# A change to a kernel

A Trainium2 kernel in raw Bass. Each change is traced through the code before it is run; then its result is given, and at the end why.

## The inputs

From the reference program:

~~~python
kernel_name = 'mk_dlrm_tower_d1_rec_r8_0c4159'
~~~

The reference program's inputs, by name, type and shape:

~~~text
dense_ctx: float32 [2048, 16]
ids: int32 [2048, 39]
tbl_0: float32 [12500, 16]
tbl_1: float32 [1000, 16]
tbl_2: float32 [12500, 16]
tbl_3: float32 [1000, 16]
tbl_4: float32 [1000, 16]
tbl_5: float32 [1250, 16]
tbl_6: float32 [1000, 16]
tbl_7: float32 [1000, 16]
tbl_8: float32 [1250, 16]
tbl_9: float32 [1000, 16]
tbl_10: float32 [1250, 16]
tbl_11: float32 [125000, 16]
tbl_12: float32 [1000, 16]
tbl_13: float32 [125000, 16]
tbl_14: float32 [12500, 16]
tbl_15: float32 [125000, 16]
tbl_16: float32 [12500, 16]
tbl_17: float32 [125000, 16]
tbl_18: float32 [12500, 16]
tbl_19: float32 [12500, 16]
tbl_20: float32 [12500, 16]
tbl_21: float32 [1000, 16]
tbl_22: float32 [125000, 16]
tbl_23: float32 [12500, 16]
tbl_24: float32 [1250, 16]
tbl_25: float32 [12500, 16]
tbl_26: float32 [1000, 16]
tbl_27: float32 [125000, 16]
tbl_28: float32 [125000, 16]
tbl_29: float32 [1000, 16]
tbl_30: float32 [1000, 16]
tbl_31: float32 [125000, 16]
tbl_32: float32 [1000, 16]
tbl_33: float32 [125000, 16]
tbl_34: float32 [1000, 16]
tbl_35: float32 [1250, 16]
tbl_36: float32 [12500, 16]
tbl_37: float32 [12500, 16]
tbl_38: float32 [1000, 16]
W_top1: float32 [272, 512]
b_top1: float32 [512]
W_top2: float32 [512, 256]
b_top2: float32 [256]
W_top3: float32 [256, 1]
L0_rec_W0: float32 [128, 1521]
L0_rec_W1: float32 [128, 4992]
~~~

## The kernel

This version passes the check below.

~~~python
from contextlib import ExitStack
import concourse.bass as bass
from concourse import mybir
ALU = mybir.AluOpType
ACT = mybir.ActivationFunctionType
F32 = mybir.dt.float32
F32R = mybir.dt.float32r
BF16 = mybir.dt.bfloat16
I32 = mybir.dt.int32
B, F, D, H = 2048, 39, 16, 128
K0, N1, N2 = 16, 512, 256
P = 128
TB = P
TILES = B // TB
COLS = 512
BB = COLS // D
BLOCKS = TB // BB
GB = P // D
GROUPS = BB // GB
SHIFTS = (F + 1) // 2
R = 3
KP = R * F
CH = -(-SHIFTS // R)
ENTRIES = (CH + 1) // 2
J = F + 1
TABLES = [f"tbl_{f}" for f in range(F)]
SLOTS = 2 * BLOCKS
PAIR = 2
S_IT = PAIR * SLOTS
TAIL = 12
ITERS = TILES // PAIR
OUT1_STEPS = 5
OUT1_J = 8
assert ENTRIES == 4 and CH * R >= SHIFTS and F % 2 == 1
def count(it, per, local):
    return it * per + local
def wait(eng, sem, value):
    if not isinstance(value, int) or value > 0:
        eng.wait_ge(sem, value)
def slots(eng, emit):
    for q in range(S_IT):
        emit(0, q)
    with eng.Fori(1, ITERS - 1, 1) as it:
        for q in range(S_IT):
            emit(it, q)
    for it in (ITERS - 1, ITERS):
        for q in range(S_IT if it < ITERS else TAIL):
            emit(it, q)
def stage(it, q, lag, every=2):
    local = (q - lag) // every
    if isinstance(it, int):
        n = it * (S_IT // every) + local
        return 0 <= n < TILES * SLOTS // every, local
    return True, local
def build(nc, dense_ctx, ids, tables, W_top1, b_top1, W_top2, b_top2, W_top3, W0, W1, out):
    with ExitStack() as ctx:
        def sb(name, shape, dt=F32):
            return ctx.enter_context(nc.sbuf_tensor(name, shape, dt))
        def ps(name, shape):
            return ctx.enter_context(nc.psum_tensor(name, shape, F32))
        def sem(name):
            return ctx.enter_context(nc.semaphore(name))
        idx = sb("idx", [P, 2, F], I32)
        emb = sb("emb", [P, 2, F, D])
        rest = sb("rest", [P, F, D])
        parts = sb("parts", [P, D, 3, F], BF16)
        embT = sb("embT", [P, 2, TB, D], BF16)
        opA = sb("opA", [P, 2, COLS])
        hi = sb("hi", [P, ENTRIES, 2, COLS], F32R)
        lo = sb("lo", [P, ENTRIES, 2, COLS], F32R)
        x1 = sb("x1", [P, 2, COLS])
        xTh = sb("xTh", [P, GROUPS, H], F32R)
        xTl = sb("xTl", [P, GROUPS, H], F32R)
        erow = sb("erow", [P, GROUPS, 2, J], F32R)
        diag = sb("diag", [P, GROUPS, GB, 2, J], F32R)
        gram = sb("gram", [P, 2, J, TB])
        w0h = sb("w0h", [P, CH, H], F32R)
        w0l = sb("w0l", [P, CH, H], F32R)
        w1T = sb("w1T", [P, F, H])
        wt1 = sb("wt1", [P, 2, N1])
        wt1d = sb("wt1d", [K0, N1])
        wt2 = sb("wt2", [P, N1 // P, N2])
        wt3 = sb("wt3", [P, N2 // P])
        bt1 = sb("bt1", [P, N1 // P])
        bt2 = sb("bt2", [P, N2 // P])
        pairs = sb("pairs", [P, CH * R, F])
        dense = sb("dense", [P, TILES, K0])
        denseT = sb("denseT", [K0, B])
        z1 = sb("z1", [P, TB])
        h1 = sb("h1", [P, N1 // P, TB])
        h2 = sb("h2", [P, N2 // P, TB])
        y = sb("y", [1, 2, TB])
        id32 = sb("id32", [P, P])
        id16 = sb("id16", [P, P], BF16)
        match = sb("match", [KP, F + SHIFTS + 1], BF16)
        pick = sb("pick", [KP, CH + 1, P], BF16)
        ring = [ps(f"ring{n}", [P, 2, COLS]) for n in range(2)]
        px = ps("px", [P, COLS])
        acc = ps("acc", [P, COLS])
        mid = ps("mid", [P, 2, COLS])
        mid16 = mid[:, :, :].bitcast(BF16)
        gflat = gram[:, :, :, :].rearrange("p a j b -> p (a j b)")
        raw1 = gflat[:, 0:H * F]
        rows = F + SHIFTS - 1
        base = J * TB
        w0r = gflat[:, base:base + rows * F]
        w0c = gflat[:, base + rows * F:base + 2 * rows * F]
        ids_in = [sem(f"ids_in{n}") for n in range(2)]
        gathered = [sem(f"gathered{n}") for n in range(2)]
        w0_in, w1_in, dense_in, mlp_in = sem("w0_in"), sem("w1_in"), sem("dense_in"), sem("mlp_in")
        consts, picks, ones_set = sem("consts"), sem("picks"), sem("ones_set")
        gather_open = sem("gather_open")
        pool_step = sem("pool_step")
        pairs_ready, pair_step = sem("pairs_ready"), sem("pair_step")
        turned = sem("turned")
        kept_act, kept_dve = sem("kept_act"), sem("kept_dve")
        top_ready, rest_ready, mid_ready, low_ready = sem("top_ready"), sem("rest_ready"), sem("mid_ready"), sem("low_ready")
        emb_turned, embT_act, embT_dve = sem("emb_turned"), sem("embT_act"), sem("embT_dve")
        picked, opA_ready, product, hi_ready, lo_ready = sem("picked"), sem("opA_ready"), sem("product"), sem("hi_ready"), sem("lo_ready")
        layer0, x1_ready, x1_turned = sem("layer0"), sem("x1_ready"), sem("x1_turned")
        xTh_ready, xTl_ready, erow_hi, erow_lo = sem("xTh_ready"), sem("xTl_ready"), sem("erow_hi"), sem("erow_lo")
        diag_in, gram_done, gram_kept = sem("diag_in"), sem("gram_done"), sem("gram_kept")
        out1_done, z1_ready, l1_done, h1_ready = sem("out1_done"), sem("z1_ready"), sem("l1_done"), sem("h1_ready")
        l2_done, h2_ready, l3_done, y_ready = sem("l2_done"), sem("h2_ready"), sem("l3_done"), sem("y_ready")
        stored = [sem(f"stored{n}") for n in range(2)]
        ids_t = ids.rearrange("(t p) f -> t p f", p=TB)
        out_t = out.rearrange("(t b) o -> t o b", b=TB)
        block = ctx.enter_context(nc.Block())
        @block.sync
        def _(sp):
            def load_ids(it, n):
                wait(sp, gathered[n], count(it, 16 * F, 0))
                src = ids_t[PAIR * it + n] if isinstance(it, int) else \
                    ids_t[bass.ds(PAIR * it + n, 1)].rearrange("a p f -> p (a f)")
                sp.dma_start(idx[:, n, :], src).then_inc(ids_in[n], 16)
            load_ids(0, 0)
            load_ids(0, 1)
            sp.dma_start(w0r[:, 0:F * F], W0).then_inc(w0_in, 16)
            sp.dma_start(w0r[:, F * F:rows * F], W0[:, 0:(rows - F) * F]).then_inc(w0_in, 16)
            sp.dma_start(raw1, W1).then_inc(w1_in, 16)
            sp.dma_start(dense[:, :, :], dense_ctx.rearrange("(t p) k -> p t k", p=TB)).then_inc(dense_in, 16)
            sp.dma_start(wt1[:, :, :], W_top1[0:2 * P, :].rearrange("(c p) n -> p c n", p=P)).then_inc(mlp_in, 16)
            sp.dma_start(wt1d[:, :], W_top1[2 * P:2 * P + K0, :]).then_inc(mlp_in, 16)
            sp.dma_start(wt2[:, :, :], W_top2.rearrange("(c p) n -> p c n", p=P)).then_inc(mlp_in, 16)
            sp.dma_start(wt3[:, :], W_top3.rearrange("(c p) n -> p (c n)", p=P), allow_slow_non_contiguous=True).then_inc(mlp_in, 16)
            sp.dma_start(bt1[:, :], b_top1.rearrange("(c p) -> p c", p=P), allow_slow_non_contiguous=True).then_inc(mlp_in, 16)
            sp.dma_start(bt2[:, :], b_top2.rearrange("(c p) -> p c", p=P), allow_slow_non_contiguous=True).then_inc(mlp_in, 16)
            def slot(it, q):
                there, k = stage(it, q, 3)
                if q % 2 and there:
                    if isinstance(it, int) and it == 0 and k == 0:
                        sp.wait_ge(ones_set, 3)
                    wait(sp, erow_hi, count(it, PAIR * BLOCKS, k + 1))
                    wait(sp, erow_lo, count(it, PAIR * BLOCKS, k + 1))
                    for b in range(GB):
                        at = slice(D * b, D * b + D)
                        sp.dma_start(diag[at, :, b, :, :].rearrange("p g a j -> p g (a j)").bitcast(F32),
                                     erow[at, :, :, :].rearrange("p g a j -> p g (a j)").bitcast(F32)).then_inc(diag_in, 16)
                if q in (4, 12):
                    n = q // 8
                    if not isinstance(it, int):
                        load_ids(it + 1, n)
                    elif it + 1 < ITERS:
                        load_ids(it + 1, n)
                there, t = stage(it, q, 19, SLOTS)
                if q % SLOTS == 3 and there:
                    wait(sp, y_ready, count(it, PAIR, t + 1))
                    dst = out_t[PAIR * it + t] if isinstance(it, int) else \
                        out_t[bass.ds(PAIR * it + t, 1)].rearrange("a o b -> (a o) b")
                    sp.dma_start(dst, y[:, t % 2, :]).then_inc(stored[t % 2], 16)
            slots(sp, slot)
            for n in range(2):
                sp.wait_ge(stored[n], 16 * TILES // 2)
        @block.gpsimd
        def _(pool):
            pool.memset(id32[:, :], 0.0).then_inc(pool_step, 1)
            pool.memset(id16[:, :], 0.0).then_inc(pool_step, 1)
            pool.memset(match[:, :], 0.0).then_inc(pool_step, 1)
            pool.wait_ge(pool_step, 3)
            for m in (id32, id16):
                pool.affine_select(out=m[:, :], in_=m[:, :], compare_op=ALU.not_equal, fill=1.0, base=0,
                                   pattern=[[-1, P]], channel_multiplier=1).then_inc(consts, 1)
            for n, m in enumerate((-1, 0, 1, 2)):
                pool.wait_ge(pool_step, 3 + n)
                pool.affine_select(out=match[:, :], in_=match[:, :], compare_op=ALU.not_equal, fill=1.0,
                                   base=-F * m, pattern=[[-1, F + SHIFTS + 1]],
                                   channel_multiplier=1).then_inc(pool_step, 1)
            pool.wait_ge(pool_step, 7)
            def gather(it, n):
                wait(pool, low_ready, count(it, PAIR, n - 1))
                wait(pool, ids_in[n], count(it, 16, 16))
                pool.sem_inc(gather_open, 1)
                for f in range(F):
                    pool.indirect_dma_start(
                        out=emb[:, n, f, :], out_offset=None, in_=tables[f],
                        in_offset=bass.IndirectOffsetOnAxis(ap=idx[:, n, f:f + 1], axis=0),
                    ).then_inc(gathered[n], 16)
            for n in range(PAIR):
                gather(0, n)
            with pool.Fori(1, ITERS, 1) as it:
                for n in range(PAIR):
                    gather(it, n)
        @block.scalar
        def _(act):
            def copy(dst, src):
                return act.activation(dst, src, ACT.Copy)
            def split_top(it, n, t):
                wait(act, gathered[n], count(it, 16 * F, 16 * F * (t // 2 + 1)))
                wait(act, emb_turned, count(it, PAIR, t))
                copy(parts[:, :, 0, :], emb[:, n, :, :].rearrange("p f d -> p d f")).then_inc(top_ready, 1)
            def split_mid(it, n, t):
                wait(act, rest_ready, count(it, PAIR, t + 1))
                copy(parts[:, :, 1, :], rest[:, :, :].rearrange("p f d -> p d f")).then_inc(mid_ready, 1)
            def keep_embT(it, n, t):
                wait(act, emb_turned, count(it, PAIR, t + 1))
                src = mid16[0:KP, 0, :].rearrange("p (d b) -> p b d", b=TB)
                copy(embT[0:KP, n, :, 0:D // 2], src).then_inc(embT_act, 1)
            act.wait_ge(turned, 1)
            copy(w0h[0:KP, :, :], mid[0:KP, :, :].rearrange("p a (c h) -> p (a c) h", h=H)[:, 0:CH, :]).then_inc(kept_act, 1)
            act.wait_ge(mlp_in, 16 * 6)
            split_top(0, 0, 0)
            split_mid(0, 0, 0)
            keep_embT(0, 0, 0)
            def slot(it, q):
                there, k = stage(it, q, 0)
                PB = PAIR * BLOCKS
                e0 = 2 * (q % 2)
                r = ENTRIES * k + e0
                if there and q % 2 == 0:
                    wait(act, picked, count(it, ENTRIES * PB, r + 1))
                    wait(act, product, count(it, ENTRIES * PB, ENTRIES * (k - 1)))
                    copy(opA[0:KP, k % 2, :], ring[0][0:KP, 0, :]).then_inc(opA_ready, 1)
                def high(e):
                    n = ENTRIES * k + e
                    wait(act, product, count(it, ENTRIES * PB, n + 1))
                    wait(act, layer0, count(it, ENTRIES * PB, n - ENTRIES + 1))
                    a = 1 if e == 0 else 0
                    copy(hi[0:KP, e, a:2, :], ring[e % 2][0:KP, a:2, :]).then_inc(hi_ready, 1)
                if there:
                    high(e0)
                split, t = stage(it, q, -SLOTS + 5, SLOTS)
                if q % SLOTS == 5 and split:
                    split_top(it, t % 2, t)
                def keep_gram(kg, half):
                    n = 2 * kg + half
                    wait(act, gram_done, count(it, 2 * PB, n + 1))
                    if kg % BLOCKS == 0 and half == 0:
                        wait(act, l1_done, count(it, PAIR, kg // BLOCKS - 1))
                    b0 = (kg % BLOCKS) * BB + half * 2 * GB
                    src = mid[:, :, 0:GB * J].rearrange("p a (b j) -> p j a b", j=J)
                    dst = gram[:, (kg // BLOCKS) % 2, :, b0:b0 + 2 * GB].rearrange("p j (a b) -> p j a b", a=2)
                    copy(dst, src).then_inc(gram_kept, 1)
                gb, kg = stage(it, q, 5)
                if q % 2 and gb:
                    keep_gram(kg, 1)
                if there:
                    high(e0 + 1)
                if q % SLOTS == 5 and split:
                    split_mid(it, t % 2, t)
                done, kx = stage(it, q, 2)
                if q % 2 == 0 and done:
                    wait(act, layer0, count(it, ENTRIES * PB, ENTRIES * (kx + 1)))
                    wait(act, x1_turned, count(it, PB, kx - 1))
                    copy(x1[:, kx % 2, :], px[:, :]).then_inc(x1_ready, 1)
                done, kx = stage(it, q, 3)
                if q % 2 and done:
                    wait(act, x1_turned, count(it, PB, kx + 1))
                    copy(erow[:, :, 0, 0:F], mid[:, 1, 0:GROUPS * J].rearrange("p (g j) -> p g j", j=J)[:, :, 0:F]).then_inc(erow_hi, 1)
                    copy(xTh[:, :, :], mid[:, 0, :].rearrange("p (g h) -> p g h", h=H)).then_inc(xTh_ready, 1)
                turn, t = stage(it, q, -SLOTS + 6, SLOTS)
                if q % SLOTS == 6 and turn:
                    keep_embT(it, t % 2, t)
                ga, kg = stage(it, q, 4)
                if q % 2 == 0 and ga:
                    keep_gram(kg, 0)
                there, t = stage(it, q, 16, SLOTS)
                if q % SLOTS == 0 and there:
                    wait(act, out1_done, count(it, PAIR, t + 1))
                    copy(z1[:, :], acc[:, 0:TB]).then_inc(z1_ready, 1)
                if q % SLOTS == 1 and there:
                    wait(act, l1_done, count(it, PAIR, t + 1))
                    for m in range(N1 // P):
                        op = act.activation(h1[:, m, :], acc[:, m * TB:(m + 1) * TB], ACT.Relu, bias=bt1[:, m:m + 1])
                    op.then_inc(h1_ready, 1)
                if q % SLOTS == 2 and there:
                    wait(act, l2_done, count(it, PAIR, t + 1))
                    for m in range(N2 // P):
                        op = act.activation(h2[:, m, :], acc[:, m * TB:(m + 1) * TB], ACT.Relu, bias=bt2[:, m:m + 1])
                    op.then_inc(h2_ready, 1)
                if q % SLOTS == 3 and there:
                    wait(act, l3_done, count(it, PAIR, t + 1))
                    wait(act, stored[t % 2], count(it, 16, 16 * (t // 2)))
                    copy(y[:, t % 2, :], acc[0:1, 0:TB]).then_inc(y_ready, 1)
            slots(act, slot)
        @block.vector
        def _(dve):
            def split_rest(it, n, t):
                wait(dve, top_ready, count(it, PAIR, t + 1))
                dve.tensor_tensor(rest[:, :, :], emb[:, n, :, :], parts[:, :, 0, :].rearrange("p d f -> p f d"),
                                  ALU.subtract).then_inc(rest_ready, 1)
            def split_low(it, n, t):
                wait(dve, mid_ready, count(it, PAIR, t + 1))
                dve.tensor_tensor(parts[:, :, 2, :], rest[:, :, :].rearrange("p f d -> p d f"), parts[:, :, 1, :],
                                  ALU.subtract).then_inc(low_ready, 1)
            def keep_embT(it, n, t):
                wait(dve, emb_turned, count(it, PAIR, t + 1))
                src = mid16[0:KP, 1, :].rearrange("p (d b) -> p b d", b=TB)
                dve.tensor_copy(embT[0:KP, n, :, D // 2:D], src).then_inc(embT_dve, 1)
            dve.memset(diag[:, :, :, :, :].bitcast(F32), 0.0).then_inc(ones_set, 1)
            dve.memset(erow[:, :, 0, F:J].bitcast(F32), 1.0).then_inc(ones_set, 1)
            dve.memset(erow[:, :, 1, F:J].bitcast(F32), 0.0).then_inc(ones_set, 1)
            dve.memset(pick[:, :, :], 0.0).then_inc(pair_step, 1)
            dve.memset(pairs[:, :, :], 0.0).then_inc(pair_step, 1)
            dve.wait_ge(pool_step, 7)
            dve.wait_ge(pair_step, 2)
            for r in range(R):
                at = slice(F * r, F * r + F)
                dve.tensor_copy(pick[:, 0, at], match[:, 0:F]).then_inc(picks, 1)
                for c in range(CH):
                    dve.tensor_copy(pick[:, 1 + c, at], match[:, R * c + r:R * c + r + F]).then_inc(picks, 1)
            dve.wait_ge(w0_in, 32)
            dve.tensor_copy(w0c.rearrange("p (i x) -> p i x", x=rows)[:, :, 0:F],
                            w0r[:, 0:F * F].rearrange("p (i x) -> p i x", x=F)).then_inc(pair_step, 1)
            dve.tensor_copy(w0c.rearrange("p (i x) -> p i x", x=rows)[:, :, F:rows],
                            w0r[:, 0:F * F].rearrange("p (i x) -> p i x", x=F)[:, :, 0:rows - F]).then_inc(pair_step, 1)
            dve.tensor_copy(pairs[:, 0, :], w0r[:, 0:(F - 1) * J + 1:J]).then_inc(pair_step, 1)
            dve.wait_ge(pair_step, 5)
            for s in range(1, SHIFTS):
                op = dve.tensor_tensor(pairs[:, s, :], w0c[:, s:s + (F - 1) * (rows + 1) + 1:rows + 1],
                                       w0r[:, s * F:s * F + (F - 1) * J + 1:J], ALU.add)
            op.then_inc(pairs_ready, 1)
            dve.wait_ge(kept_act, 1)
            dve.tensor_tensor(w0l[0:KP, :, :], mid[0:KP, :, :].rearrange("p a (c h) -> p (a c) h", h=H)[:, 0:CH, :],
                              w0h[0:KP, :, :].bitcast(F32), ALU.subtract).then_inc(kept_dve, 1)
            turns = 1
            for j in range(0, F, 8):
                n = min(8, F - j)
                turns += 1
                dve.wait_ge(turned, turns)
                dve.tensor_copy(w1T[:, j:j + n, :], mid[:, :, :].rearrange("p a (c h) -> p (a c) h", h=H)[:, 0:n, :]).then_inc(kept_dve, 1)
            for t in range(0, TILES, 8):
                turns += 1
                dve.wait_ge(turned, turns)
                dve.tensor_copy(denseT[:, t * TB:(t + 8) * TB], mid[0:K0, :, :].rearrange("p a b -> p (a b)")).then_inc(kept_dve, 1)
            split_rest(0, 0, 0)
            split_low(0, 0, 0)
            keep_embT(0, 0, 0)
            def slot(it, q):
                PB = PAIR * BLOCKS
                there, k = stage(it, q, 0)
                e0 = 2 * (q % 2)
                def multiply(e):
                    n = ENTRIES * k + e
                    wait(dve, picked, count(it, ENTRIES * PB, n + 1))
                    if e == 0:
                        wait(dve, opA_ready, count(it, PB, k + 1))
                        a, by = 1, opA[0:KP, k % 2, :]
                        dve.tensor_tensor(ring[0][0:KP, 1, :], ring[0][0:KP, 1, :], by, ALU.mult).then_inc(product, 1)
                    else:
                        by = opA[0:KP, k % 2, :].rearrange("p (a n) -> p a n", a=1).broadcast_to([KP, 2, COLS])
                        dve.tensor_tensor(ring[e % 2][0:KP, :, :], ring[e % 2][0:KP, :, :], by, ALU.mult).then_inc(product, 1)
                def low(e):
                    n = ENTRIES * k + e
                    wait(dve, hi_ready, count(it, ENTRIES * PB, n + 1))
                    wait(dve, layer0, count(it, ENTRIES * PB, n - ENTRIES + 1))
                    a = 1 if e == 0 else 0
                    dve.tensor_tensor(lo[0:KP, e, a:2, :], ring[e % 2][0:KP, a:2, :],
                                      hi[0:KP, e, a:2, :].bitcast(F32), ALU.subtract).then_inc(lo_ready, 1)
                if there:
                    multiply(e0)
                    multiply(e0 + 1)
                split, t = stage(it, q, -SLOTS + 5, SLOTS)
                if q % SLOTS == 5 and split:
                    split_rest(it, t % 2, t)
                if there:
                    low(e0)
                    low(e0 + 1)
                done, kx = stage(it, q, 3)
                if q % 2 and done:
                    wait(dve, erow_hi, count(it, PB, kx + 1))
                    dve.tensor_tensor(erow[:, :, 1, 0:F], mid[:, 1, 0:GROUPS * J].rearrange("p (g j) -> p g j", j=J)[:, :, 0:F],
                                      erow[:, :, 0, 0:F].bitcast(F32), ALU.subtract).then_inc(erow_lo, 1)
                    wait(dve, xTh_ready, count(it, PB, kx + 1))
                    dve.tensor_tensor(xTl[:, :, :], mid[:, 0, :].rearrange("p (g h) -> p g h", h=H),
                                      xTh[:, :, :].bitcast(F32), ALU.subtract).then_inc(xTl_ready, 1)
                if q % SLOTS == 5 and split:
                    split_low(it, t % 2, t)
                turn, t = stage(it, q, -SLOTS + 6, SLOTS)
                if q % SLOTS == 6 and turn:
                    keep_embT(it, t % 2, t)
            slots(dve, slot)
        @block.tensor
        def _(pe):
            def turn_embedding(it, n, t):
                for d in range(D):
                    if d == 0:
                        wait(pe, low_ready, count(it, PAIR, t + 1))
                    op = pe.transpose(mid16[0:KP, d // 8, (d % 8) * TB:(d % 8 + 1) * TB],
                                      parts[:, d, :, :].rearrange("p a f -> p (a f)"), id16[:, :])
                op.then_inc(emb_turned, 1)
            pe.wait_ge(consts, 2)
            pe.wait_ge(pairs_ready, 1)
            for c in range(CH):
                op = pe.transpose(mid[0:KP, c // 4, (c % 4) * H:(c % 4 + 1) * H],
                                  pairs[:, R * c:R * c + R, :].rearrange("p s i -> p (s i)"), id32[:, :])
            op.then_inc(turned, 1)
            pe.wait_ge(w1_in, 16)
            for n, j0 in enumerate(range(0, F, 8)):
                pe.wait_ge(kept_dve, n + 1)
                for j in range(j0, min(j0 + 8, F)):
                    c = j - j0
                    op = pe.transpose(mid[:, c // 4, (c % 4) * H:(c % 4 + 1) * H], raw1[:, j:j + (H - 1) * F + 1:F], id32[:, :])
                op.then_inc(turned, 1)
            pe.wait_ge(dense_in, 16)
            for m, t0 in enumerate(range(0, TILES, 8)):
                pe.wait_ge(kept_dve, n + 2 + m)
                for c in range(8):
                    op = pe.transpose(mid[0:K0, c // 4, (c % 4) * TB:(c % 4 + 1) * TB], dense[:, t0 + c, :], id32[:, :])
                op.then_inc(turned, 1)
            pe.wait_ge(kept_dve, n + 3 + m)
            turn_embedding(0, 0, 0)
            pe.wait_ge(picks, R * (CH + 1))
            pe.wait_ge(mlp_in, 16 * 6)
            def slot(it, q):
                PB = PAIR * BLOCKS
                def choose(k, e):
                    n = ENTRIES * k + e
                    if k % BLOCKS == 0 and e == 0:
                        wait(pe, embT_act, count(it, PAIR, k // BLOCKS + 1))
                        wait(pe, embT_dve, count(it, PAIR, k // BLOCKS + 1))
                    wait(pe, lo_ready, count(it, ENTRIES * PB, n - 1))
                    b0 = (k % BLOCKS) * BB
                    cols = embT[0:KP, (k // BLOCKS) % 2, b0:b0 + BB, :].rearrange("p b d -> p (b d)")
                    for a in range(2):
                        op = pe.matmul(ring[e % 2][:, a, :], pick[:, 2 * e + a, :], cols, start=True, stop=True)
                    op.then_inc(picked, 1)
                def convolve(k, e):
                    n = ENTRIES * k + e
                    if e == 0:
                        wait(pe, x1_ready, count(it, PB, k))
                    chunks = [(a, 2 * e + a - 1) for a in range(2) if 2 * e + a]
                    wait(pe, hi_ready, count(it, ENTRIES * PB, n + 1))
                    for a, c in chunks:
                        pe.matmul(px[:, :], w0h[0:KP, c, :], hi[0:KP, e, a, :], start=(c == 0), stop=False)
                        pe.matmul(px[:, :], w0l[0:KP, c, :], hi[0:KP, e, a, :], start=False, stop=False)
                    wait(pe, lo_ready, count(it, ENTRIES * PB, n + 1))
                    for a, c in chunks:
                        op = pe.matmul(px[:, :], w0h[0:KP, c, :], lo[0:KP, e, a, :], start=False, stop=(c == CH - 1))
                    op.then_inc(layer0, 1)
                def correlate(kg, half):
                    for a in range(2):
                        g = 2 * half + a
                        terms = ((xTh, 0), (xTl, 0), (xTh, 1))
                        for m, (x, part) in enumerate(terms):
                            op = pe.matmul(mid[:, a, 0:GB * J], x[:, g, :], diag[:, g, :, part, :],
                                           start=(m == 0), stop=(m == len(terms) - 1))
                    op.then_inc(gram_done, 1)
                def second(t, part):
                    if part == 0:
                        wait(pe, gram_kept, count(it, 2 * PB, 2 * BLOCKS * (t + 1)))
                        wait(pe, y_ready, count(it, PAIR, t))
                    for j in range(part * OUT1_J, min(F, (part + 1) * OUT1_J)):
                        op = pe.matmul(acc[:, 0:TB], w1T[:, j, :], gram[:, t % 2, j, :], start=(j == 0), stop=(j == F - 1))
                    if part == OUT1_STEPS - 1:
                        op.then_inc(out1_done, 1)
                there, k = stage(it, q, 0)
                last, kl = stage(it, q, 1)
                e0 = 2 * (q % 2)
                el = 2 - e0
                if there:
                    choose(k, e0)
                if last:
                    convolve(kl, el)
                if there:
                    choose(k, e0 + 1)
                turn, t = stage(it, q, -SLOTS + 6, SLOTS)
                if q % SLOTS == 6 and turn:
                    _, kx = stage(it, q, 4)
                    wait(pe, xTl_ready, count(it, PB, kx + 1))
                    turn_embedding(it, t % 2, t)
                gb, kg = stage(it, q, 5)
                if q % 2 and gb:
                    wait(pe, gram_kept, count(it, 2 * PB, 2 * kg + 1))
                    correlate(kg, 1)
                if last:
                    convolve(kl, el + 1)
                ga, kg = stage(it, q, 4)
                if q % 2 == 0 and ga:
                    wait(pe, diag_in, count(it, 16 * GB * PB, 16 * GB * (kg + 1)))
                    wait(pe, xTh_ready, count(it, PB, kg + 1))
                    wait(pe, xTl_ready, count(it, PB, kg + 1))
                    if q % SLOTS == 6 and turn:
                        wait(pe, embT_act, count(it, PAIR, t + 1))
                        wait(pe, embT_dve, count(it, PAIR, t + 1))
                    correlate(kg, 0)
                done, kx = stage(it, q, 3)
                if q % 2 and done:
                    wait(pe, x1_ready, count(it, PB, kx + 1))
                    wait(pe, gram_kept, count(it, 2 * PB, 2 * kx))
                    b0 = (kx % BLOCKS) * BB
                    for g in range(GROUPS):
                        pe.transpose(mid[:, 0, g * H:(g + 1) * H], x1[:, kx % 2, g * P:(g + 1) * P], id32[:, :])
                    for g in range(GROUPS):
                        cols = embT[0:KP, (kx // BLOCKS) % 2, b0 + g * GB:b0 + (g + 1) * GB, :].rearrange("p b d -> p (b d)")
                        op = pe.matmul(mid[:, 1, g * J:g * J + F], cols, match[:, 0:F], start=True, stop=True)
                    op.then_inc(x1_turned, 1)
                there, t = stage(it, q, 12, SLOTS)
                if q % SLOTS >= 4 and there:
                    second(t, q % SLOTS - 4)
                there, t = stage(it, q, 16, SLOTS)
                if q % SLOTS == 0 and there:
                    second(t, 4)
                if q % SLOTS == 1 and there:
                    wait(pe, z1_ready, count(it, PAIR, t + 1))
                    at = slice((PAIR * it + t) * TB, (PAIR * it + t + 1) * TB) if isinstance(it, int) else \
                        bass.ds(it * (PAIR * TB) + t * TB, TB)
                    for m in range(N1 // P):
                        w = slice(m * P, (m + 1) * P)
                        o = acc[:, m * TB:(m + 1) * TB]
                        pe.matmul(o, wt1[:, 0, w], gram[:, t % 2, F, :], start=True, stop=False)
                        pe.matmul(o, wt1[:, 1, w], z1[:, :], start=False, stop=False)
                        op = pe.matmul(o, wt1d[:, w], denseT[:, at], start=False, stop=True)
                    op.then_inc(l1_done, 1)
                if q % SLOTS == 2 and there:
                    wait(pe, h1_ready, count(it, PAIR, t + 1))
                    for m in range(N2 // P):
                        for c in range(N1 // P):
                            op = pe.matmul(acc[:, m * TB:(m + 1) * TB], wt2[:, c, m * P:(m + 1) * P], h1[:, c, :],
                                           start=(c == 0), stop=(c == N1 // P - 1))
                    op.then_inc(l2_done, 1)
                if q % SLOTS == 3 and there:
                    wait(pe, h2_ready, count(it, PAIR, t + 1))
                    for c in range(N2 // P):
                        op = pe.matmul(acc[0:1, 0:TB], wt3[:, c:c + 1], h2[:, c, :], start=(c == 0), stop=(c == N2 // P - 1))
                    op.then_inc(l3_done, 1)
            slots(pe, slot)
def kernel(**inputs):
    import numpy as _np
    import concourse.bacc as _bacc
    from concourse.bass_utils import run_bass_kernel_spmd as _run
    nc = _bacc.Bacc("TRN2", target_bir_lowering=False, num_devices=1)
    arrays, dram = {}, {}
    names = ["dense_ctx", "ids"] + TABLES + ["W_top1", "b_top1", "W_top2", "b_top2", "W_top3", "L0_rec_W0", "L0_rec_W1"]
    for name in names:
        a = _np.ascontiguousarray(inputs[name])
        arrays[f"in_{name}"] = a
        dram[name] = nc.dram_tensor(f"in_{name}", a.shape, mybir.dt.from_np(a.dtype), kind="ExternalInput").ap()
    y = nc.dram_tensor("out_y", (B, 1), F32, kind="ExternalOutput").ap()
    build(nc, dram["dense_ctx"], dram["ids"], [dram[n] for n in TABLES], dram["W_top1"], dram["b_top1"],
          dram["W_top2"], dram["b_top2"], dram["W_top3"], dram["L0_rec_W0"], dram["L0_rec_W1"], y)
    r = _run(nc, [arrays], core_ids=[0])
    return r.results[0]["out_y"]
~~~

## The check

Each version is built for the chip and then run in the instruction-level simulator with its race detector on. The run must end, and the outputs must be finite and agree with the reference within bounds. A version can fail by a data race, a semaphore race, a deadlock, NaN or inf, wrong values, a read of memory that it has not written, or a refusal by the build. The simulator fills memory that was never written with NaN and refuses most reads of bytes that still belong to an earlier tile.

## Change 1, to the kernel above

~~~diff
--- before.py
+++ after.py
@@ -27,7 +27,7 @@
 SLOTS = 2 * BLOCKS
 PAIR = 2
 S_IT = PAIR * SLOTS
-TAIL = 12
+TAIL = 14
 ITERS = TILES // PAIR
 OUT1_STEPS = 5
 OUT1_J = 8
@@ -69,10 +69,10 @@
         hi = sb("hi", [P, ENTRIES, 2, COLS], F32R)
         lo = sb("lo", [P, ENTRIES, 2, COLS], F32R)
         x1 = sb("x1", [P, 2, COLS])
-        xTh = sb("xTh", [P, GROUPS, H], F32R)
-        xTl = sb("xTl", [P, GROUPS, H], F32R)
-        erow = sb("erow", [P, GROUPS, 2, J], F32R)
-        diag = sb("diag", [P, GROUPS, GB, 2, J], F32R)
+        xTh = sb("xTh", [P, 2, GROUPS, H], F32R)
+        xTl = sb("xTl", [P, 2, GROUPS, H], F32R)
+        erow = sb("erow", [P, 2, GROUPS, 2, J], F32R)
+        diag = sb("diag", [P, 2, GROUPS, GB, 2, J], F32R)
         gram = sb("gram", [P, 2, J, TB])
         w0h = sb("w0h", [P, CH, H], F32R)
         w0l = sb("w0l", [P, CH, H], F32R)
@@ -119,7 +119,8 @@
         picked, opA_ready, product, hi_ready, lo_ready = sem("picked"), sem("opA_ready"), sem("product"), sem("hi_ready"), sem("lo_ready")
         layer0, x1_ready, x1_turned = sem("layer0"), sem("x1_ready"), sem("x1_turned")
         xTh_ready, xTl_ready, erow_hi, erow_lo = sem("xTh_ready"), sem("xTl_ready"), sem("erow_hi"), sem("erow_lo")
-        diag_in, gram_done, gram_kept = sem("diag_in"), sem("gram_done"), sem("gram_kept")
+        diag_in = [sem(f"diag_in{n}") for n in range(2)]
+        gram_done, gram_kept = sem("gram_done"), sem("gram_kept")
         out1_done, z1_ready, l1_done, h1_ready = sem("out1_done"), sem("z1_ready"), sem("l1_done"), sem("h1_ready")
         l2_done, h2_ready, l3_done, y_ready = sem("l2_done"), sem("h2_ready"), sem("l3_done"), sem("y_ready")
         stored = [sem(f"stored{n}") for n in range(2)]
@@ -154,16 +155,16 @@
                     wait(sp, erow_lo, count(it, PAIR * BLOCKS, k + 1))
                     for b in range(GB):
                         at = slice(D * b, D * b + D)
-                        sp.dma_start(diag[at, :, b, :, :].rearrange("p g a j -> p g (a j)").bitcast(F32),
-                                     erow[at, :, :, :].rearrange("p g a j -> p g (a j)").bitcast(F32)).then_inc(diag_in, 16)
+                        sp.dma_start(diag[at, k % 2, :, b, :, :].rearrange("p g a j -> p g (a j)").bitcast(F32),
+                                     erow[at, k % 2, :, :, :].rearrange("p g a j -> p g (a j)").bitcast(F32)).then_inc(diag_in[k % 2], 16)
                 if q in (4, 12):
                     n = q // 8
                     if not isinstance(it, int):
                         load_ids(it + 1, n)
                     elif it + 1 < ITERS:
                         load_ids(it + 1, n)
-                there, t = stage(it, q, 19, SLOTS)
-                if q % SLOTS == 3 and there:
+                there, t = stage(it, q, 21, SLOTS)
+                if q % SLOTS == 5 and there:
                     wait(sp, y_ready, count(it, PAIR, t + 1))
                     dst = out_t[PAIR * it + t] if isinstance(it, int) else \
                         out_t[bass.ds(PAIR * it + t, 1)].rearrange("a o b -> (a o) b")
@@ -250,7 +251,7 @@
                     src = mid[:, :, 0:GB * J].rearrange("p a (b j) -> p j a b", j=J)
                     dst = gram[:, (kg // BLOCKS) % 2, :, b0:b0 + 2 * GB].rearrange("p j (a b) -> p j a b", a=2)
                     copy(dst, src).then_inc(gram_kept, 1)
-                gb, kg = stage(it, q, 5)
+                gb, kg = stage(it, q, 7)
                 if q % 2 and gb:
                     keep_gram(kg, 1)
                 if there:
@@ -265,29 +266,30 @@
                 done, kx = stage(it, q, 3)
                 if q % 2 and done:
                     wait(act, x1_turned, count(it, PB, kx + 1))
-                    copy(erow[:, :, 0, 0:F], mid[:, 1, 0:GROUPS * J].rearrange("p (g j) -> p g j", j=J)[:, :, 0:F]).then_inc(erow_hi, 1)
-                    copy(xTh[:, :, :], mid[:, 0, :].rearrange("p (g h) -> p g h", h=H)).then_inc(xTh_ready, 1)
+                    wait(act, diag_in[kx % 2], count(it, 16 * GB * PB // 2, 16 * GB * (kx // 2)))
+                    copy(erow[:, kx % 2, :, 0, 0:F], mid[:, 1, 0:GROUPS * J].rearrange("p (g j) -> p g j", j=J)[:, :, 0:F]).then_inc(erow_hi, 1)
+                    copy(xTh[:, kx % 2, :, :], mid[:, 0, :].rearrange("p (g h) -> p g h", h=H)).then_inc(xTh_ready, 1)
                 turn, t = stage(it, q, -SLOTS + 6, SLOTS)
                 if q % SLOTS == 6 and turn:
                     keep_embT(it, t % 2, t)
-                ga, kg = stage(it, q, 4)
+                ga, kg = stage(it, q, 6)
                 if q % 2 == 0 and ga:
                     keep_gram(kg, 0)
-                there, t = stage(it, q, 16, SLOTS)
-                if q % SLOTS == 0 and there:
+                there, t = stage(it, q, 18, SLOTS)
+                if q % SLOTS == 2 and there:
                     wait(act, out1_done, count(it, PAIR, t + 1))
                     copy(z1[:, :], acc[:, 0:TB]).then_inc(z1_ready, 1)
-                if q % SLOTS == 1 and there:
+                if q % SLOTS == 3 and there:
                     wait(act, l1_done, count(it, PAIR, t + 1))
                     for m in range(N1 // P):
                         op = act.activation(h1[:, m, :], acc[:, m * TB:(m + 1) * TB], ACT.Relu, bias=bt1[:, m:m + 1])
                     op.then_inc(h1_ready, 1)
-                if q % SLOTS == 2 and there:
+                if q % SLOTS == 4 and there:
                     wait(act, l2_done, count(it, PAIR, t + 1))
                     for m in range(N2 // P):
                         op = act.activation(h2[:, m, :], acc[:, m * TB:(m + 1) * TB], ACT.Relu, bias=bt2[:, m:m + 1])
                     op.then_inc(h2_ready, 1)
-                if q % SLOTS == 3 and there:
+                if q % SLOTS == 5 and there:
                     wait(act, l3_done, count(it, PAIR, t + 1))
                     wait(act, stored[t % 2], count(it, 16, 16 * (t // 2)))
                     copy(y[:, t % 2, :], acc[0:1, 0:TB]).then_inc(y_ready, 1)
@@ -306,9 +308,9 @@
                 wait(dve, emb_turned, count(it, PAIR, t + 1))
                 src = mid16[0:KP, 1, :].rearrange("p (d b) -> p b d", b=TB)
                 dve.tensor_copy(embT[0:KP, n, :, D // 2:D], src).then_inc(embT_dve, 1)
-            dve.memset(diag[:, :, :, :, :].bitcast(F32), 0.0).then_inc(ones_set, 1)
-            dve.memset(erow[:, :, 0, F:J].bitcast(F32), 1.0).then_inc(ones_set, 1)
-            dve.memset(erow[:, :, 1, F:J].bitcast(F32), 0.0).then_inc(ones_set, 1)
+            dve.memset(diag[:, :, :, :, :, :].bitcast(F32), 0.0).then_inc(ones_set, 1)
+            dve.memset(erow[:, :, :, 0, F:J].bitcast(F32), 1.0).then_inc(ones_set, 1)
+            dve.memset(erow[:, :, :, 1, F:J].bitcast(F32), 0.0).then_inc(ones_set, 1)
             dve.memset(pick[:, :, :], 0.0).then_inc(pair_step, 1)
             dve.memset(pairs[:, :, :], 0.0).then_inc(pair_step, 1)
             dve.wait_ge(pool_step, 7)
@@ -378,11 +380,11 @@
                 done, kx = stage(it, q, 3)
                 if q % 2 and done:
                     wait(dve, erow_hi, count(it, PB, kx + 1))
-                    dve.tensor_tensor(erow[:, :, 1, 0:F], mid[:, 1, 0:GROUPS * J].rearrange("p (g j) -> p g j", j=J)[:, :, 0:F],
-                                      erow[:, :, 0, 0:F].bitcast(F32), ALU.subtract).then_inc(erow_lo, 1)
+                    dve.tensor_tensor(erow[:, kx % 2, :, 1, 0:F], mid[:, 1, 0:GROUPS * J].rearrange("p (g j) -> p g j", j=J)[:, :, 0:F],
+                                      erow[:, kx % 2, :, 0, 0:F].bitcast(F32), ALU.subtract).then_inc(erow_lo, 1)
                     wait(dve, xTh_ready, count(it, PB, kx + 1))
-                    dve.tensor_tensor(xTl[:, :, :], mid[:, 0, :].rearrange("p (g h) -> p g h", h=H),
-                                      xTh[:, :, :].bitcast(F32), ALU.subtract).then_inc(xTl_ready, 1)
+                    dve.tensor_tensor(xTl[:, kx % 2, :, :], mid[:, 0, :].rearrange("p (g h) -> p g h", h=H),
+                                      xTh[:, kx % 2, :, :].bitcast(F32), ALU.subtract).then_inc(xTl_ready, 1)
                 if q % SLOTS == 5 and split:
                     split_low(it, t % 2, t)
                 turn, t = stage(it, q, -SLOTS + 6, SLOTS)
@@ -452,7 +454,7 @@
                         g = 2 * half + a
                         terms = ((xTh, 0), (xTl, 0), (xTh, 1))
                         for m, (x, part) in enumerate(terms):
-                            op = pe.matmul(mid[:, a, 0:GB * J], x[:, g, :], diag[:, g, :, part, :],
+                            op = pe.matmul(mid[:, a, 0:GB * J], x[:, kg % 2, g, :], diag[:, kg % 2, g, :, part, :],
                                            start=(m == 0), stop=(m == len(terms) - 1))
                     op.then_inc(gram_done, 1)
                 def second(t, part):
@@ -478,17 +480,18 @@
                     _, kx = stage(it, q, 4)
                     wait(pe, xTl_ready, count(it, PB, kx + 1))
                     turn_embedding(it, t % 2, t)
-                gb, kg = stage(it, q, 5)
+                gb, kg = stage(it, q, 7)
                 if q % 2 and gb:
                     wait(pe, gram_kept, count(it, 2 * PB, 2 * kg + 1))
                     correlate(kg, 1)
                 if last:
                     convolve(kl, el + 1)
-                ga, kg = stage(it, q, 4)
+                ga, kg = stage(it, q, 6)
                 if q % 2 == 0 and ga:
-                    wait(pe, diag_in, count(it, 16 * GB * PB, 16 * GB * (kg + 1)))
-                    wait(pe, xTh_ready, count(it, PB, kg + 1))
-                    wait(pe, xTl_ready, count(it, PB, kg + 1))
+                    wait(pe, diag_in[kg % 2], count(it, 16 * GB * PB // 2, 16 * GB * (kg // 2 + 1)))
+                    after = 0 if isinstance(it, int) and it * PB + kg + 1 == TILES * BLOCKS else 1
+                    wait(pe, xTh_ready, count(it, PB, kg + 1 + after))
+                    wait(pe, xTl_ready, count(it, PB, kg + 1 + after))
                     if q % SLOTS == 6 and turn:
                         wait(pe, embT_act, count(it, PAIR, t + 1))
                         wait(pe, embT_dve, count(it, PAIR, t + 1))
@@ -496,7 +499,7 @@
                 done, kx = stage(it, q, 3)
                 if q % 2 and done:
                     wait(pe, x1_ready, count(it, PB, kx + 1))
-                    wait(pe, gram_kept, count(it, 2 * PB, 2 * kx))
+                    wait(pe, gram_kept, count(it, 2 * PB, 2 * kx - 2))
                     b0 = (kx % BLOCKS) * BB
                     for g in range(GROUPS):
                         pe.transpose(mid[:, 0, g * H:(g + 1) * H], x1[:, kx % 2, g * P:(g + 1) * P], id32[:, :])
@@ -504,13 +507,11 @@
                         cols = embT[0:KP, (kx // BLOCKS) % 2, b0 + g * GB:b0 + (g + 1) * GB, :].rearrange("p b d -> p (b d)")
                         op = pe.matmul(mid[:, 1, g * J:g * J + F], cols, match[:, 0:F], start=True, stop=True)
                     op.then_inc(x1_turned, 1)
-                there, t = stage(it, q, 12, SLOTS)
-                if q % SLOTS >= 4 and there:
-                    second(t, q % SLOTS - 4)
-                there, t = stage(it, q, 16, SLOTS)
-                if q % SLOTS == 0 and there:
-                    second(t, 4)
-                if q % SLOTS == 1 and there:
+                there, t = stage(it, q, 14, SLOTS)
+                if (q - 14) % SLOTS < OUT1_STEPS and there:
+                    second(t, (q - 14) % SLOTS)
+                there, t = stage(it, q, 18, SLOTS)
+                if q % SLOTS == 3 and there:
                     wait(pe, z1_ready, count(it, PAIR, t + 1))
                     at = slice((PAIR * it + t) * TB, (PAIR * it + t + 1) * TB) if isinstance(it, int) else \
                         bass.ds(it * (PAIR * TB) + t * TB, TB)
@@ -521,14 +522,14 @@
                         pe.matmul(o, wt1[:, 1, w], z1[:, :], start=False, stop=False)
                         op = pe.matmul(o, wt1d[:, w], denseT[:, at], start=False, stop=True)
                     op.then_inc(l1_done, 1)
-                if q % SLOTS == 2 and there:
+                if q % SLOTS == 4 and there:
                     wait(pe, h1_ready, count(it, PAIR, t + 1))
                     for m in range(N2 // P):
                         for c in range(N1 // P):
                             op = pe.matmul(acc[:, m * TB:(m + 1) * TB], wt2[:, c, m * P:(m + 1) * P], h1[:, c, :],
                                            start=(c == 0), stop=(c == N1 // P - 1))
                     op.then_inc(l2_done, 1)
-                if q % SLOTS == 3 and there:
+                if q % SLOTS == 5 and there:
                     wait(pe, h2_ready, count(it, PAIR, t + 1))
                     for c in range(N2 // P):
                         op = pe.matmul(acc[0:1, 0:TB], wt3[:, c:c + 1], h2[:, c, :], start=(c == 0), stop=(c == N2 // P - 1))
~~~

### Trace

1. Hunks in order.
 - `TAIL` 12→14.
 - `xTh`, `xTl`, `erow`, `diag` gain a parity dimension of 2.
 - `diag_in` becomes two semaphores.
 - SP: diag DMAs use `k % 2`; the store moves from lag 19 to 21.
 - ACT: `keep_gram` lags 5/4→7/6; new `diag_in` wait before `erow`; the z1/h1/h2/y stages move two slots later.
 - DVE: memsets cover both parities; `erow_lo` and `xTl` writes are indexed by `kx % 2`.
 - PE: `correlate` lags 5/4→7/6; its waits on `xTh_ready`/`xTl_ready` become `kg + 1 + after`; the turn's wait drops from `2 * kx` to `2 * kx - 2`; `second` and the MLP layers shift by two slots.

2. Constants: BB = 32, BLOCKS = 4, GB = 8, GROUPS = 4, SLOTS = 8, S_IT = 16, PB = 8, TILES = 16, ITERS = 8. There are 64 blocks over 128 slots. The last store is at slot 8·15+21 = 141, which is it = 8, q = 13; `TAIL = 14` covers it.

3. Space. Per partition `xTh` and `xTl` grow by 2 KiB each, `erow` by 4·2·40·4 = 1280 bytes, and `diag` by 4·8·2·40·4 = 10240 bytes, about 15 KiB in all. Among the larger printed tensors are `gram` 40 KiB, `hi` and `lo` 16 KiB each, `w1T` about 19.5 KiB, `denseT` 8 KiB, `embT` 8 KiB and `wt2` 4 KiB. With the others the sum is near 170 KiB, below the roughly 208 KiB usable. Memset and DMA patterns keep partitions in dimension 0, and the `[:, :, :, 0, F:J]` memset has three free dimensions.

4. Does `diag_in[p]` admit an ambiguous wait? A DMA group adds 8·16 = 128, and each parity adds 512 per iteration, matching `16 * GB * PB // 2`. For q = 1, kx = -1 and kx//2 = -1; at it = 1 this asks for 512-128 = 384, exactly the three earlier odd blocks 1, 3, 5. ACT waits for the preceding same-parity group before writing the next `erow`, so two groups of one parity are never in flight together.

5. Is a `diag` or `xTh` parity overwritten while `correlate` reads it? DMA k+2 needs erow k+2, which needs `x1_turned` k+3. That turn, in slot 2k+7, follows `correlate(k, 1)` in the same PE slot and waits `gram_kept` 2(k+2)-2 = 2k+2. Hence block k has been correlated and copied before its parity is reused.

6. Tile phase. `keep_gram` for block 4t+3 half 1 is at slot 8t+13 and `second(t, 0)` at 8t+14, waiting `gram_kept` 8(t+1). Parts 0 to 4 fall at q%8 = 6, 7, 0, 1, 2. z1 at 8t+18, l1 at 8t+19, y at 8t+21; `second(t+1, 0)` at 8t+22 waits `y_ready` t+1. The `gram` parity is reused by tile t+2 at 8t+22 after an `l1_done` wait of t+1. These close on their counts.

7. `mid`, first trips. Its two banks hold, in turn, the output of turn kx (slot 2kx+3), `correlate(kg, 0)` (slot 2kg+6) and `correlate(kg, 1)` (slot 2kg+7); while there is a next tile, `turn_embedding` writes both banks too, ahead of the correlate in the slots with q%8 = 6. Slot 5: turn 1. Slot 6: `turn_embedding` waits `xTl_ready` 2, then `correlate(0, 0)` waits `xTh_ready` 2, `xTl_ready` 2 and both embT counts. Slot 7: `correlate(0, 1)` waits `gram_kept` 1; turn 2 waits `gram_kept` 2. Slot 8: `correlate(1, 0)` waits `xTl_ready` 3. Since `erow_lo` precedes `xTl` on DVE's strict FIFO queue, bank 1 is read by then.

8. Middle trip, deadlock question. At slot 2kg+7 PE's correlate needs only ACT's `keep_gram(kg, 0)` from the previous slot. ACT's `keep_gram(kg, 1)` comes before its `erow` copy, and PE's turn comes after that correlate. SP's diag DMA for kx was issued two blocks before its parity is awaited again. No cycle appears.

9. What protects `mid` between `correlate(kg-1, 1)` and `correlate(kg, 0)`? The latter has no `gram_kept` wait of its own. In the middle of the run the protection is turn kg+1, lying between them at slot 2kg+5, with `wait(pe, gram_kept, count(it, 2 * PB, 2 * kx - 2))`, equal to 2kg. Is there such a turn for the last block?

10. Last trip. Block 63: `correlate(63, 0)` is at slot 132 (it = 8, q = 4), where kg = -1 locally and `it * PB + kg + 1` = 64, so `after` = 0. The turn in slot 131 (it = 8, q = 3) would be kx = 0, n = 64, and `stage` returns false because n < 64 fails. The turn and its `gram_kept` wait are therefore absent.

11. PE from slot 131: `correlate(62, 1)` waits `gram_kept` 125, writes `mid[:, a, 0:320]` in both banks and increments `gram_done` to 126. `choose` and `convolve` are past their ends. `second` is off, since (3-14)%8 = 5. Layer 1 of tile 14 waits `z1_ready` 15, which ACT sets in slot 130, before its `keep_gram(62, 1)` in slot 131. Slot 132: `correlate(63, 0)` waits `diag_in[1]` 4096, `xTh_ready` 64 and `xTl_ready` 64, all produced by work of slot 129. The `h1_ready` wait of slot 132 comes after the correlate.

12. ACT at slot 131 waits `gram_done` 126 and copies `mid[:, :, 0:GB * J]` into `gram`, then sets `gram_kept` to 126. Nothing on PE waits for 126 before `correlate(63, 0)` writes the same banks and bytes with `start=True`. The next wait, `gram_kept` 127 for `correlate(63, 1)`, comes too late. The twelve layer-1 matmuls in between only give ACT time; they order nothing. The Trainium skill's PSUM page says that a TensorE write and a ScalarE access to one bank and quadrant need a semaphore between them. Before the change, turn 63 with its wait of 126 stood directly ahead of this correlate.

13. Weighing. Every earlier reuse of `mid` closes through the turn's wait or the `xTl_ready` counts. At the very end PE's write of block 63's first half is unordered with ACT's read of block 62's second half. The race detector should report it whatever the timing; values could well come out right otherwise. No deadlock or build refusal is visible ahead of it, so a data race on `mid` in the tail is forecast.

Verdict before the run: it fails with a data race (chance of passing: 7 in 100).

### Result

The version failed with a data race.

~~~text
PsumBankConflict: PSUM bank conflict (core 0): PE WRITE(mid) and the earlier Activation READ(mid) both use PSUM bank 6, partitions 0-31, and nothing orders them: the earlier instruction is Activation instruction #800 and engine PE is only synchronized with Activation instructions through #799.
Prior Instruction I-1776 : ACT Activation wait:S[gram_done]>=126 out=[dt.float32@gram_set+5200:[[10240, 128], [128, 40], [1, 16]]] in=[dt.float32@mid_set:[[1024, 128], [1, 40], [512, 2], [40, 8]], 0, 1, 0] func=ActivationFunctionType.Copy  update:S[gram_kept]++1
Current Instruction I-4906 :  PE Matmult wait:S[xTl_ready]>=64 out=[dt.float32@mid_set:[[1024, 128], [1, 320]]] in=[dt.float32r@diag_set+2560:[[5120, 128], [80, 8], [1, 40]], dt.float32r@xTh_set+512:[[1024, 128], [1, 128]]] start_tensor_calc=True stop_tensor_calc=False tile_size=(128, 128) tile_position=(0, 0) 
~~~

## Trying a fix

Steps 10 and 12 found this fault. Activation #800 is `keep_gram(62, 1)`, waiting `gram_done` 126. The PE matmul waiting `xTl_ready` 64 is `correlate(63, 0)`, writing `mid`. With no turn 64, it needs its own `gram_kept` wait of 126.

~~~diff
--- before.py
+++ after.py
@@ -490,4 +490,5 @@
                 if q % 2 == 0 and ga:
                     wait(pe, diag_in[kg % 2], count(it, 16 * GB * PB // 2, 16 * GB * (kg // 2 + 1)))
+                    wait(pe, gram_kept, count(it, 2 * PB, 2 * kg))
                     after = 0 if isinstance(it, int) and it * PB + kg + 1 == TILES * BLOCKS else 1
                     wait(pe, xTh_ready, count(it, PB, kg + 1 + after))
~~~

For block 63, `count(8, 16, -2)` gives 126, so the write follows the reported ACT read. Elsewhere the value equals the wait already made by the preceding turn, so no block gains a new dependency. ACT reaches `keep_gram(62, 1)` in slot 131 without needing slot 132 of PE, so no cycle forms. The remaining risk is a fault in the last slots that this race hid; `correlate(63, 1)` and the shifted last layers have matching counts. Chance of passing: 90 in 100.

The patched version passed the check.

The run confirms the cause: the patched version passed, though not on a chip. The patch cures the fault. The forecast's "so no block gains a new dependency" is false of block 63, whose correlate newly waits for 126; that is the cure. For the other blocks the preceding turn's wait already covers the new one. At block 63 PE only loses the freedom to run its correlate ahead of that copy, and the lags and parities stay.

## Why change 1 failed

The deciding rule, in the message and on the Trainium skill's PSUM page, is that PE and ScalarE accesses to one bank and quadrant need ordering. In the passing kernel turn 63, with `2 * kx`, protected these lines. By that page an overlap raises `PSUM_COLLISION` and mostly spoils the read, so a run on a chip could go wrong too; none is shown here.

The trace in hindsight. The trace's forecast was right, by the right cause. Steps 9 to 12 decided it.

Step 3 is false: "near 170 KiB". After the change the `sb` tensors add up to 190,332 bytes, about 186 KiB, still below the roughly 208 KiB usable; near 170 KiB is the sum before the change.

Step 12 is false in "directly ahead of this correlate": in the old kernel turn 63 is in slot 129, the twelve layer-1 matmuls of tile 14 follow it, and `correlate(63, 0)` comes in slot 130. That turn's wait still held.

Step 13 is false in "Every earlier reuse of `mid` closes through the turn's wait or the `xTl_ready` counts": `correlate(kg, 1)` rests on its own `gram_kept` wait of `2 * kg + 1`, and a `correlate(kg, 0)` that follows `turn_embedding` also rests on the `embT_act` and `embT_dve` waits. Those reuses are ordered, so the forecast stands.

The pass of the patched version, with one added wait, settles in the simulator the doubts of steps 4 to 8 on `diag_in`, the parities, the tile phase and deadlock.

To carry over. When a pipeline stage is delayed and its buffer wait is left to a neighbouring stage's later trip, check the last trip, where that neighbour no longer runs, and see which remaining wait covers the last reader of the shared PSUM bank.
